# First full raw-Bass version of the layer: normalisation, gated FFN and grouped causal attention, with split-float32r matmuls and hand-placed semaphores on five engines

A Trainium2 kernel in raw Bass, reviewed for correctness before it was run.

## The reference

~~~python
import numpy as np
import jax
import jax.numpy as jnp
def _softmax(x, axis=-1):
    return jax.nn.softmax(x, axis=axis)
def _gelu(x):
    return jax.nn.gelu(x, approximate=True)
def _silu(x):
    return jax.nn.silu(x)
def _sigmoid(x):
    return jax.nn.sigmoid(x)
def _layernorm(x, axis=-1, eps=1e-05):
    m = jnp.mean(x, axis=axis, keepdims=True)
    v = jnp.var(x, axis=axis, keepdims=True)
    return (x - m) / jnp.sqrt(v + eps)
def _scatter_add(tgt, idx, src, axis=0):
    return tgt.at[idx].add(src)
def _segment_sum(src, seg, n):
    return jax.ops.segment_sum(src, seg, n)
kernel_name = 'mk_recurrent_d1_jaxref_r8_f6554f'
def setup_inputs(seed: int=0):
    np.random.seed(seed)
    _w = jnp.asarray
    def _L0_attn_setup():
        import jax, jax.numpy as jnp
        import numpy as np
        B, L, D = (2, 256, 256)
        H, G, E = (16, 4, 128)
        KV = H // G
        OUT = D
        key = jax.random.key(seed)
        ks = jax.random.split(key, 12)
        s_in = 1.0 / np.sqrt(D)
        s_o = 1.0 / np.sqrt(H * E)
        return {'x': jax.random.normal(ks[0], (B, L, D), jnp.float32), 'Wq': jax.random.normal(ks[1], (D, H * E), jnp.float32) * s_in, 'bq': jnp.zeros((H * E,), jnp.float32), 'Wk': jax.random.normal(ks[2], (D, KV * E), jnp.float32) * s_in, 'bk': jnp.zeros((KV * E,), jnp.float32), 'Wv': jax.random.normal(ks[3], (D, KV * E), jnp.float32) * s_in, 'bv': jnp.zeros((KV * E,), jnp.float32), 'Wo': jax.random.normal(ks[4], (H * E, OUT), jnp.float32) * s_o, 'bo': jnp.zeros((OUT,), jnp.float32), 'gamma': jnp.ones((OUT,), jnp.float32), 'beta': jnp.zeros((OUT,), jnp.float32)}
    _L0_attn_in = _L0_attn_setup()
    def _L0_ffn_setup():
        import jax, jax.numpy as jnp
        import numpy as np
        HIDDEN = 256
        INTER = 1024
        BATCH, LOCAL_SEQ = (2, 512)
        key = jax.random.key(seed)
        k1, k2, k3 = jax.random.split(key, 3)
        h_shard = jax.random.normal(k1, (BATCH, LOCAL_SEQ, HIDDEN), dtype=jnp.float32)
        w_gate_up = jax.random.normal(k2, (2 * INTER, HIDDEN), dtype=jnp.float32) * 0.02
        w_down = jax.random.normal(k3, (HIDDEN, INTER), dtype=jnp.float32) * 0.02
        return {'h_shard': h_shard, 'w_gate_up': w_gate_up, 'w_down': w_down}
    _L0_ffn_in = _L0_ffn_setup()
    _d = {'L0_attn_x': _L0_attn_in['x'], 'L0_attn_Wq': _L0_attn_in['Wq'], 'L0_attn_bq': _L0_attn_in['bq'], 'L0_attn_Wk': _L0_attn_in['Wk'], 'L0_attn_bk': _L0_attn_in['bk'], 'L0_attn_Wv': _L0_attn_in['Wv'], 'L0_attn_bv': _L0_attn_in['bv'], 'L0_attn_Wo': _L0_attn_in['Wo'], 'L0_attn_bo': _L0_attn_in['bo'], 'L0_attn_gamma': _L0_attn_in['gamma'], 'L0_attn_beta': _L0_attn_in['beta'], 'L0_ffn_w_gate_up': _L0_ffn_in['w_gate_up'], 'L0_ffn_w_down': _L0_ffn_in['w_down']}
    _x0 = _d['L0_attn_x']
    _d['L0_attn_x'] = jax.random.normal(jax.random.fold_in(jax.random.key(seed), 1), (4, 512, 256), dtype=_x0.dtype)
    del _x0
    return _d
def reference(L0_attn_x, L0_attn_Wq, L0_attn_bq, L0_attn_Wk, L0_attn_bk, L0_attn_Wv, L0_attn_bv, L0_attn_Wo, L0_attn_bo, L0_attn_gamma, L0_attn_beta, L0_ffn_w_gate_up, L0_ffn_w_down):
    def _L0_attn_ref(x, Wq, bq, Wk, bk, Wv, bv, Wo, bo, gamma, beta):
        import jax, jax.numpy as jnp
        import numpy as np
        B, L, D = (2, 256, 256)
        H, G, E = (16, 4, 128)
        KV = H // G
        OUT = D
        b, l, _ = x.shape
        Q = (x @ Wq + bq).reshape(b, l, H, E)
        K = (x @ Wk + bk).reshape(b, l, KV, E)
        V = (x @ Wv + bv).reshape(b, l, KV, E)
        K = jnp.broadcast_to(K[:, :, None, :, :], (b, l, G, KV, E)).reshape(b, l, H, E)
        V = jnp.broadcast_to(V[:, :, None, :, :], (b, l, G, KV, E)).reshape(b, l, H, E)
        scores = jnp.einsum('blhe,bmhe->bhlm', Q, K) / np.sqrt(E).astype(np.float32)
        mask = jnp.triu(jnp.ones((l, l), jnp.float32), k=1) * -1000000000.0
        attn = jax.nn.softmax(scores + mask[None, None, :, :], axis=-1)
        ctx = jnp.einsum('bhlm,bmhe->blhe', attn, V).reshape(b, l, H * E)
        y = jax.nn.gelu(ctx @ Wo + bo, approximate=False)
        r = x + y
        mu = jnp.mean(r, axis=-1, keepdims=True)
        var = jnp.var(r, axis=-1, keepdims=True)
        return (r - mu) * jax.lax.rsqrt(var + 1e-05) * gamma + beta
    def _L0_ffn_ref(h_shard, w_gate_up, w_down):
        import jax, jax.numpy as jnp
        import numpy as np
        HIDDEN = 256
        INTER = 1024
        BATCH, LOCAL_SEQ = (2, 512)
        batch, local_seq, hidden = h_shard.shape
        gate_up = jnp.einsum('bsh,oh->bso', h_shard, w_gate_up)
        gate, up = jnp.split(gate_up, 2, axis=-1)
        h = jax.nn.silu(gate) * up
        out = jnp.einsum('bsi,hi->bsh', h, w_down)
        return out
    x = L0_attn_x
    xn = _layernorm(x, axis=-1)
    s = _L0_attn_ref(xn, L0_attn_Wq, L0_attn_bq, L0_attn_Wk, L0_attn_bk, L0_attn_Wv, L0_attn_bv, L0_attn_Wo, L0_attn_bo, L0_attn_gamma, L0_attn_beta)
    g = _silu(_L0_ffn_ref(xn, L0_ffn_w_gate_up, L0_ffn_w_down))
    x = x + s * g
    return x
_drawn_inputs = setup_inputs
def setup_inputs(seed=0):
    import zlib
    import numpy as np
    out = dict(_drawn_inputs(seed))
    spreads = {'L0_attn_bq': (0.0, 0.8),
     'L0_attn_bk': (0.0, 0.8),
     'L0_attn_bv': (0.0, 0.8),
     'L0_attn_bo': (0.0, 0.8),
     'L0_attn_gamma': (1.0, 0.6),
     'L0_attn_beta': (0.0, 0.8)}
    factors = {'L0_attn_Wq': 8.0,
     'L0_attn_Wk': 8.0,
     'L0_attn_Wv': 8.0,
     'L0_attn_Wo': 8.0,
     'L0_ffn_w_gate_up': 2.798}
    for name, (base, spread) in spreads.items():
        noise = np.random.default_rng([zlib.crc32(name.encode()), seed]).standard_normal(out[name].shape)
        drawn = base * np.exp(spread * noise) if base else spread * noise
        out[name] = jnp.asarray(drawn.astype(out[name].dtype))
    for name, factor in factors.items():
        out[name] = (out[name] * factor).astype(out[name].dtype)
    return out
~~~

## The kernel

A first version; none has passed the check yet.

The kernel computes the whole layer on one core. It normalises x, builds a transposed copy, runs the gated FFN into a DRAM scratch, then runs causal grouped-query attention with exact GELU, a second normalisation and the gated residual. Each matmul operand is split into a float32r high and low part, and three passes recover near-float32 accuracy. Weights stream through two raw slots, with ScalarE making the high parts and VectorE or GpSimd the low parts. In attention, a static merged schedule interleaves projections and scores with transposes, value products and output products, so that TensorE stays busy.

~~~python
import math
from contextlib import ExitStack
import numpy as np
import concourse.bass as bass
from concourse import mybir
F32 = mybir.dt.float32
F32R = mybir.dt.float32r
ALU = mybir.AluOpType
ACT = mybir.ActivationFunctionType
P = 128
B, L, D = 4, 512, 256
H, KV, E = 16, 4, 128
G = H // KV
F = 1024
DC = D // P
FC = F // P
T = L // P
EPS = 1e-5
SCALE = 1.0 / math.sqrt(E)
MASK = -1e9 / SCALE
BIG = 3.0e38
PASSES = ((0, 1), (1, 0), (0, 0))
PIECE = 2048
RAW_SLOTS = 2
UNITS = KV * T
def kv_of(u):
    return u // T
def tile_of(u):
    return T - 1 - u % T
def main_steps():
    for u in range(UNITS):
        n = tile_of(u) + 1
        for j in range(n):
            yield ("t", u, j)
            if j == 0 and u:
                yield ("o", u - 1)
            if j:
                yield ("p", u, j - 1)
        yield ("p", u, n - 1)
    yield ("o", UNITS - 1)
def side_steps():
    for kv in range(KV):
        yield from (("k", kv), ("v", kv))
        yield ("q", kv, 0)
        yield ("w", kv)
        yield from (("q", kv, g) for g in range(1, G))
        for i in range(T):
            yield from (("s", kv * T + i, g) for g in range(G))
def cost(step):
    kind = step[0]
    if kind in "kvq":
        return 3 * DC * L
    if kind == "w":
        return T * 2 * P
    if kind == "s":
        return 3 * max(2 * P, (tile_of(step[1]) + 1) * P)
    if kind == "t":
        return G * 2 * P
    if kind == "p":
        return 3 * G * P
    return 3 * G * D
LEAD = 5 * 3 * DC * L + T * 2 * P + 3 * DC * L + G * 3 * (L + (T - 1) * P)
def merged_steps():
    side = list(side_steps())
    main = list(main_steps())
    lead = LEAD
    side_all, main_all = sum(map(cost, side)), sum(map(cost, main[:main.index(("t", UNITS - 2, 0))]))
    out, done_side, done_main = [], 0, 0
    for m in main:
        while side and (done_side < lead + done_main * (side_all - lead) / main_all
                        or m[0] == "t" and ("s", m[1], G - 1) in side):
            out.append(side.pop(0))
            done_side += cost(out[-1])
        out.append(m)
        done_main += cost(m)
    return out
STEPS = merged_steps()
PROJ_OF_KV = 3 + G
PROJ_ALL = KV * PROJ_OF_KV
PROJ_INDEX = {s: n for n, s in enumerate(s for s in STEPS if s[0] in "kvwq")}
PAIR_INDEX = {s[1:]: n for n, s in enumerate(s for s in STEPS if s[0] == "t")}
PAIRS = len(PAIR_INDEX)
SCORES_ALL = UNITS * G
for _u in range(UNITS):
    assert STEPS.index(("s", _u, G - 1)) < STEPS.index(("t", _u, 0))
    assert _u < T or STEPS.index(("t", _u - T, tile_of(_u))) < STEPS.index(("s", _u, 0))
def build(nc, x, wq, wk, wv, wo, wgu, wd, bqkv, rows, ident_in, mask_in, g_scratch, out):
    ctx = ExitStack()
    def sb(name, shape, dt=F32, stack=ctx):
        return stack.enter_context(nc.sbuf_tensor(name, shape, dt))
    def pb(name, shape, stack=ctx):
        return stack.enter_context(nc.psum_tensor(name, shape, F32))
    def sem(name):
        return ctx.enter_context(nc.semaphore(name))
    def pair(name, shape, stack=ctx):
        return [sb(f"{name}_{part}", shape, F32R, stack) for part in ("hi", "lo")]
    def f32(ap):
        return ap.bitcast(F32)
    x_v = x.rearrange("b (t p) d -> b p t d", p=P)
    out_v = out.rearrange("b (t p) d -> b p t d", p=P)
    g_v = g_scratch.rearrange("b (t p) d -> b p t d", p=P)
    wq_s = pair("wq", [P, DC, H * E])
    wk_s = pair("wk", [P, DC, KV * E])
    wv_s = pair("wv", [P, DC, KV * E])
    wo_s = pair("wo", [P, H, D])
    xnT = pair("xnT", [P, DC, B * L])
    norm = sb("norm", [P, B, T, 2])
    bias = sb("bias", [P, H + 2 * KV])
    rowc = sb("rowc", [P, 3, D])
    ident = sb("ident", [P, P])
    mask = sb("mask", [P, L])
    neghalf = sb("neghalf", [P, T])
    bo_row, gamma_row, beta_row = (rowc[:, i, :] for i in range(3))
    early = ExitStack()
    wgu_s = pair("wgu", [P, DC, 2 * F], early)
    wd_s = pair("wd", [P, FC, D], early)
    raw = [sb(f"raw{i}", [P, PIECE], F32, early) for i in range(RAW_SLOTS)]
    first = ExitStack()
    x_all = sb("x_all", [P, B, T, D], F32, first)
    xn = sb("xn", [P, T, D], F32, first)
    stats1 = sb("stats1", [P, T, 6], F32, first)
    mv1 = sb("mv1", [P, T, 2], F32, first)
    ve1 = sb("ve1", [P, T], F32, first)
    first.close()
    gate = sb("gate", [P, 2, L], F32, early)
    hid = sb("hid", [P, L], F32, early)
    hidT = [pair(f"hidT{i}", [P, L], early) for i in range(2)]
    g_out = sb("g_out", [P, T, D], F32, early)
    early.close()
    qT = [pair(f"qT{g}", [P, L]) for g in range(G)]
    kT = pair("kT", [P, L])
    vT = sb("vT", [P, L])
    v_s = [pair(f"v{i}", [P, T, E]) for i in range(2)]
    probs = [sb(f"probs{t}", [P, G, (t + 1) * P]) for t in range(T)]
    PT_SLOTS = 3
    pT = [pair(f"pT{i}", [P, G * P]) for i in range(PT_SLOTS)]
    cT = pair("cT", [P, G * P])
    y = sb("y", [P, T, D])
    least = sb("least", [P, UNITS, G])
    total = sb("total", [P, UNITS, G])
    inv = sb("inv", [P, UNITS, G])
    x_b = sb("x_b", [P, T, D])
    g_b = sb("g_b", [P, T, D])
    xn_b = sb("xn_b", [P, T, D])
    res = sb("res", [P, T, D])
    stats3 = sb("stats3", [P, T, 6])
    mv3 = sb("mv3", [P, T, 2])
    ve3 = sb("ve3", [P, T])
    rstd3 = sb("rstd3", [P, T])
    bank = [pb(f"bank{i}", [P, 4, P]) for i in range(4)]
    down_ps = pb("down_ps", [P, T, L])
    flat = [b[:].rearrange("p a n -> p (a n)") for b in bank]
    xT_ps = flat[0:2]
    gate_ps, up_ps = flat[0:2], flat[2:4]
    scores_ps = flat[0:2]
    probsT_ps = flat[2:4]
    proj_ps = [down_ps[:, 0, :], down_ps[:, 1, :]]
    ctx_ps = down_ps[:, 2, :]
    y_ps = down_ps[:, 3, 0:D]
    x_in, const_in = sem("x_in"), sem("const_in")
    raw_in = [sem(f"raw_in{i}") for i in range(RAW_SLOTS)]
    raw_hi, raw_split = sem("raw_hi"), sem("raw_split")
    stats_done, aggr_done, var_made, rstd_made = sem("stats_done"), sem("aggr_done"), sem("var_made"), sem("rstd_made")
    norm_kept, xn_made, xT_done, xT_hi, xT_split = sem("norm_kept"), sem("xn_made"), sem("xT_done"), sem("xT_hi"), sem("xT_split")
    gate_done, up_done, gate_silu, hid_made, hid_hi, hid_split = (
        sem("gate_done"), sem("up_done"), sem("gate_silu"), sem("hid_made"), sem("hid_hi"), sem("hid_split"))
    down_done, g_made, g_stored = sem("down_done"), sem("g_made"), sem("g_stored")
    proj_done, proj_hi, proj_split = sem("proj_done"), sem("proj_hi"), sem("proj_split")
    scores_done, masked, exp_done, inv_made, probs_made = (
        sem("scores_done"), sem("masked"), sem("exp_done"), sem("inv_made"), sem("probs_made"))
    probsT_done, probsT_hi, probsT_split = sem("probsT_done"), sem("probsT_hi"), sem("probsT_split")
    ctx_done, ctx_hi, ctx_split = sem("ctx_done"), sem("ctx_hi"), sem("ctx_split")
    y_done, y_added = sem("y_done"), sem("y_added")
    x_b_in, g_b_in, xn_b_made, gelu_done, res_made = (
        sem("x_b_in"), sem("g_b_in"), sem("xn_b_made"), sem("gelu_done"), sem("res_made"))
    stats3_done, aggr3_done, var3_made, rstd3_made, z_made, out_made, out_stored, pool_chain = (
        sem("stats3_done"), sem("aggr3_done"), sem("var3_made"), sem("rstd3_made"), sem("z_made"),
        sem("out_made"), sem("out_stored"), sem("pool_chain"))
    consts_set = sem("consts_set")
    wgu_v = wgu.rearrange("(c p) (g n) -> p c g n", p=P, g=2)
    wd_v = wd.rearrange("(c p) n -> p c n", p=P)
    wq_v = wq.rearrange("(c p) n -> p c n", p=P)
    wk_v = wk.rearrange("(c p) n -> p c n", p=P)
    wv_v = wv.rearrange("(c p) n -> p c n", p=P)
    wo_v = wo.rearrange("(h p) n -> p h n", p=P)
    half = F // 2
    pieces = []
    def gate_up_cols(w, lo, c):
        return w[:, c, :].rearrange("p (g n) -> p g n", g=2)[:, :, lo:lo + half]
    for lo in (0, half):
        pieces.append([(wgu_v[:, c, :, lo:lo + half], (c * 2 * half, 2 * half, 2),
                        [gate_up_cols(w, lo, c) for w in wgu_s]) for c in range(DC)])
    pieces.append([(wd_v, (0, FC * D, FC), [w[:, :, :] for w in wd_s])])
    pieces.append([(wk_v, (0, DC * KV * E, DC), [w[:, :, :] for w in wk_s]),
                   (wv_v, (DC * KV * E, DC * KV * E, DC), [w[:, :, :] for w in wv_s])])
    for c in range(DC):
        pieces.append([(wq_v[:, c:c + 1, :], (0, H * E, 1), [w[:, c:c + 1, :] for w in wq_s])])
    for i in range(2):
        hs = slice(i * H // 2, (i + 1) * H // 2)
        pieces.append([(wo_v[:, hs, :], (0, H // 2 * D, H // 2), [w[:, hs, :] for w in wo_s])])
    FFN_PIECES = 3
    FFN_PARTS = sum(len(p) for p in pieces[:FFN_PIECES])
    ALL_PARTS = sum(len(p) for p in pieces)
    def raw_view(k, at):
        start, width, n = at
        return raw[k % RAW_SLOTS][:, start:start + width].rearrange("p (a n) -> p a n", a=n)
    def parts():
        n = 0
        for k, piece in enumerate(pieces):
            for _, at, dst in piece:
                yield n, k, at, dst
                n += 1
    def landed(eng, k):
        eng.wait_ge(raw_in[k % RAW_SLOTS], 16 * len(pieces[k]) + 16 * sum(
            len(pieces[i]) for i in range(k % RAW_SLOTS, k, RAW_SLOTS)))
    block = ctx.enter_context(nc.Block())
    @block.sync
    def _(sp):
        for b in range(B):
            sp.dma_start(x_all[:, b], x_v[b]).then_inc(x_in, 16)
        sp.dma_start(ident[:], ident_in).then_inc(const_in, 16)
        done_parts = 0
        for k, piece in enumerate(pieces):
            if k >= RAW_SLOTS:
                done_parts += len(pieces[k - RAW_SLOTS])
                sp.wait_ge(raw_split, done_parts)
            for src, at, _ in piece:
                sp.dma_start(raw_view(k, at), src).then_inc(raw_in[k % RAW_SLOTS], 16)
            if k == 0:
                sp.dma_start(mask[:], mask_in).then_inc(const_in, 16)
                sp.dma_start(bias[:], bqkv).then_inc(const_in, 16)
                sp.dma_start(rowc[:], rows).then_inc(const_in, 16)
        for b in range(B):
            sp.wait_ge(g_made, b + 1)
            sp.dma_start(g_v[b], g_out[:]).then_inc(g_stored, 16)
        sp.wait_ge(g_stored, 16 * B)
        sp.wait_ge(down_done, B)
        for b in range(B):
            sp.dma_start(x_b[:], x_v[b]).then_inc(x_b_in, 16)
            sp.dma_start(g_b[:], g_v[b]).then_inc(g_b_in, 16)
            sp.wait_ge(out_made, b + 1)
            sp.dma_start(out_v[b], res[:]).then_inc(out_stored, 16)
            sp.wait_ge(out_stored, 16 * b + 16)
    @block.gpsimd
    def _(pool):
        nc.gpsimd.memset(neghalf[:], -0.5).then_inc(pool_chain, 1)
        pool.wait_ge(pool_chain, 1)
        with pool.Fori(0, B) as b:
            pool.wait_ge(var_made, b + 1)
            nc.gpsimd.tensor_tensor(mv1[:, :, 1], ve1[:], neghalf[:], ALU.pow).then_inc(rstd_made, 1)
        for n, k, at, (hi, lo) in parts():
            if k >= FFN_PIECES:
                pool.wait_ge(raw_hi, n + 1)
                nc.gpsimd.tensor_tensor(lo, raw_view(k, at), f32(hi), ALU.subtract).then_inc(raw_split, 1)
        with pool.Fori(0, B) as b:
            chain = 0
            for step in STEPS:
                if step[0] == "s":
                    _, u, g = step
                    n = u * G + g
                    pool.wait_ge(inv_made, b * SCORES_ALL + n + 1)
                    p = probs[tile_of(u)][:, g, :]
                    nc.gpsimd.tensor_tensor(p, p, inv[:, u, g:g + 1].to_broadcast([P, (tile_of(u) + 1) * P]),
                                            ALU.mult).then_inc(probs_made, 1)
            pool.wait_ge(gelu_done, b + 1)
            pool.wait_ge(xn_b_made, b + 1)
            nc.gpsimd.tensor_tensor(res[:], res[:], xn_b[:], ALU.add).then_inc(res_made, 1)
            pool.wait_ge(var3_made, b + 1)
            nc.gpsimd.tensor_tensor(rstd3[:], ve3[:], neghalf[:], ALU.pow).then_inc(rstd3_made, 1)
            pool.wait_ge(z_made, b + 1)
            pool.wait_ge(g_b_in, 16 * b + 16)
            def over_tiles(row):
                return row.rearrange("p (a n) -> p a n", a=1).to_broadcast([P, T, D])
            for other, op in ((over_tiles(gamma_row), ALU.mult), (over_tiles(beta_row), ALU.add),
                              (g_b[:], ALU.mult)):
                nc.gpsimd.tensor_tensor(res[:], res[:], other, op).then_inc(pool_chain, 1)
                chain += 1
                pool.wait_ge(pool_chain, b * 3 + 1 + chain)
            nc.gpsimd.tensor_tensor(res[:], res[:], x_b[:], ALU.add).then_inc(out_made, 1)
    @block.scalar
    def _(act):
        def weight_hi(n, k, at, hi):
            landed(act, k)
            nc.scalar.activation(hi, raw_view(k, at), ACT.Copy).then_inc(raw_hi, 1)
        with act.Fori(0, B) as b:
            for c in range(DC):
                act.wait_ge(xT_done, b * DC + c + 1)
                nc.scalar.activation(xnT[0][:, c, bass.ds(b * L, L)], xT_ps[c], ACT.Copy).then_inc(xT_hi, 1)
        for n, k, at, (hi, lo) in parts():
            weight_hi(n, k, at, hi) if k < FFN_PIECES else None
        def chunk(b, c):
            act.wait_ge(gate_done, b * FC + c + 1)
            nc.scalar.activation(gate[:, c % 2], gate_ps[c % 2], ACT.Silu).then_inc(gate_silu, 1)
            act.wait_ge(hid_made, b * FC + c + 1)
            nc.scalar.activation(hidT[c % 2][0][:], hid[:], ACT.Copy).then_inc(hid_hi, 1)
        for n, k, at, (hi, lo) in parts():
            weight_hi(n, k, at, hi) if k >= FFN_PIECES else None
        with act.Fori(0, B) as b:
            for c in range(FC):
                chunk(b, c)
            act.wait_ge(down_done, b + 1)
            nc.scalar.activation(g_out[:], down_ps[:, :, 0:D], ACT.Silu).then_inc(g_made, 1)
            act.wait_ge(g_stored, 16 * b + 16)
        with act.Fori(0, B) as b:
            for step in STEPS:
                if step[0] in "kwq":
                    n = PROJ_INDEX[step]
                    kv = step[1]
                    act.wait_ge(proj_done, b * PROJ_ALL + n + 1)
                    if step[0] == "k":
                        nc.scalar.activation(kT[0][:], proj_ps[n % 2], ACT.Identity,
                                             bias=bias[:, H + kv:H + kv + 1]).then_inc(proj_hi, 1)
                    elif step[0] == "q":
                        h = step[2] * KV + kv
                        nc.scalar.activation(qT[step[2]][0][:], proj_ps[n % 2], ACT.Identity,
                                             bias=bias[:, h:h + 1]).then_inc(proj_hi, 1)
                    else:
                        nc.scalar.activation(v_s[kv % 2][0][:].rearrange("p t e -> p (t e)"), proj_ps[n % 2],
                                             ACT.Copy).then_inc(proj_hi, 1)
                elif step[0] == "s":
                    _, u, g = step
                    n = u * G + g
                    p = probs[tile_of(u)][:, g, :]
                    act.wait_ge(masked, b * SCORES_ALL + n + 1)
                    nc.scalar.activation(p, p, ACT.Exp, bias=least[:, u, g:g + 1], scale=-1.0,
                                         accum_out=total[:, u, g:g + 1]).then_inc(exp_done, 1)
                elif step[0] == "t":
                    r = PAIR_INDEX[step[1:]]
                    act.wait_ge(probsT_done, b * PAIRS + r + 1)
                    nc.scalar.activation(pT[r % PT_SLOTS][0][:], probsT_ps[r % 2], ACT.Copy).then_inc(probsT_hi, 1)
                elif step[0] == "p" and step[2] == tile_of(step[1]):
                    act.wait_ge(ctx_done, b * UNITS + step[1] + 1)
                    nc.scalar.activation(cT[0][:], ctx_ps, ACT.Copy).then_inc(ctx_hi, 1)
            act.wait_ge(y_added, b * UNITS + UNITS)
            nc.scalar.activation(res[:], y[:], ACT.Gelu).then_inc(gelu_done, 1)
    @block.vector
    def _(dve):
        dve.wait_ge(x_in, 16 * B)
        with dve.Fori(0, B) as b:
            for t in range(T):
                last = nc.vector.bn_stats(stats1[:, t, :], x_all[:, bass.ds(b, 1), t, :])
            last.then_inc(stats_done, 1)
            dve.wait_ge(stats_done, b + 1)
            dve.wait_ge(x_in, 16 * B)
            for t in range(T):
                last = nc.vector.bn_aggr(mv1[:, t, :], stats1[:, t, :])
            last.then_inc(aggr_done, 1)
            dve.wait_ge(aggr_done, b + 1)
            nc.vector.tensor_scalar(ve1[:], mv1[:, :, 1], EPS, None, ALU.add).then_inc(var_made, 1)
            dve.wait_ge(rstd_made, b + 1)
            nc.vector.tensor_copy(norm[:, bass.ds(b, 1)], mv1[:].rearrange("p (a t) k -> p a t k", a=1)).then_inc(norm_kept, 1)
            for t in range(T):
                last = nc.vector.tensor_scalar(xn[:, t, :], x_all[:, bass.ds(b, 1), t, :], mv1[:, t, 0:1],
                                               mv1[:, t, 1:2], ALU.subtract, ALU.mult)
            last.then_inc(xn_made, 1)
            for c in range(DC):
                dve.wait_ge(xT_hi, b * DC + c + 1)
                part = [w[:, c, bass.ds(b * L, L)] for w in xnT]
                nc.vector.tensor_tensor(part[1], xT_ps[c], f32(part[0]), ALU.subtract).then_inc(xT_split, 1)
        for n, k, at, (hi, lo) in parts():
            if k < FFN_PIECES:
                dve.wait_ge(raw_hi, n + 1)
                nc.vector.tensor_tensor(lo, raw_view(k, at), f32(hi), ALU.subtract).then_inc(raw_split, 1)
        with dve.Fori(0, B) as b:
            for c in range(FC):
                dve.wait_ge(up_done, b * FC + c + 1)
                dve.wait_ge(gate_silu, b * FC + c + 1)
                nc.vector.tensor_tensor(hid[:], gate[:, c % 2], up_ps[c % 2], ALU.mult).then_inc(hid_made, 1)
                dve.wait_ge(hid_hi, b * FC + c + 1)
                nc.vector.tensor_tensor(hidT[c % 2][1][:], hid[:], f32(hidT[c % 2][0][:]),
                                        ALU.subtract).then_inc(hid_split, 1)
        def low_part(step, b):
            if step[0] == "t":
                r = PAIR_INDEX[step[1:]]
                dve.wait_ge(probsT_hi, b * PAIRS + r + 1)
                hi, lo = pT[r % PT_SLOTS]
                nc.vector.tensor_tensor(lo[:], probsT_ps[r % 2], f32(hi[:]), ALU.subtract).then_inc(probsT_split, 1)
            elif step[0] == "s":
                _, u, g = step
                dve.wait_ge(exp_done, b * SCORES_ALL + u * G + g + 1)
                nc.vector.reciprocal(inv[:, u, g:g + 1], total[:, u, g:g + 1]).then_inc(inv_made, 1)
            elif step[0] in "kwq":
                n = PROJ_INDEX[step]
                kv = step[1]
                dve.wait_ge(proj_hi, b * (PROJ_ALL - KV) + n + 1 - PROJ_V_BEFORE[n])
                if step[0] == "w":
                    hi, lo = (w[:].rearrange("p t e -> p (t e)") for w in v_s[kv % 2])
                    nc.vector.tensor_tensor(lo, proj_ps[n % 2], f32(hi), ALU.subtract).then_inc(proj_split, 1)
                else:
                    h = H + kv if step[0] == "k" else step[2] * KV + kv
                    hi, lo = kT if step[0] == "k" else qT[step[2]]
                    nc.vector.scalar_tensor_tensor(lo[:], proj_ps[n % 2], bias[:, h:h + 1], f32(hi[:]),
                                                   ALU.add, ALU.subtract).then_inc(proj_split, 1)
            else:
                dve.wait_ge(ctx_hi, b * UNITS + step[1] + 1)
                hi, lo = cT
                nc.vector.tensor_tensor(lo[:], ctx_ps, f32(hi[:]), ALU.subtract).then_inc(ctx_split, 1)
        with dve.Fori(0, B) as b:
            owed = None
            for step in STEPS:
                if step[0] != "s" and owed:
                    low_part(owed, b)
                    owed = None
                if step[0] == "s":
                    _, u, g = step
                    t = tile_of(u)
                    n = u * G + g
                    dve.wait_ge(scores_done, b * SCORES_ALL + n + 1)
                    dve.wait_ge(const_in, 64)
                    nc.vector.tensor_tensor_reduce(
                        out=probs[t][:, g, :], in0=scores_ps[n % 2][:, 0:(t + 1) * P],
                        in1=mask[:, (T - 1 - t) * P:], scale=-SCALE, scalar=BIG, op0=ALU.add, op1=ALU.min,
                        accum_out=least[:, u, g:g + 1]).then_inc(masked, 1)
                    if owed:
                        low_part(owed, b)
                    owed = step
                elif step[0] == "v":
                    n = PROJ_INDEX[step]
                    dve.wait_ge(proj_done, b * PROJ_ALL + n + 1)
                    h = H + KV + step[1]
                    nc.vector.tensor_scalar(vT[:], proj_ps[n % 2], bias[:, h:h + 1], None,
                                            ALU.add).then_inc(proj_split, 1)
                elif step[0] == "o":
                    u = step[1]
                    t = tile_of(u)
                    dve.wait_ge(y_done, b * UNITS + u + 1)
                    base = bo_row if kv_of(u) == 0 else y[:, t, :]
                    nc.vector.tensor_tensor(y[:, t, :], y_ps, base, ALU.add).then_inc(y_added, 1)
                elif step[0] == "p":
                    if step[2] == tile_of(step[1]):
                        owed = step
                else:
                    owed = step
            dve.wait_ge(x_b_in, 16 * b + 16)
            for t in range(T):
                last = nc.vector.tensor_scalar(xn_b[:, t, :], x_b[:, t, :], norm[:, bass.ds(b, 1), t, 0],
                                               norm[:, bass.ds(b, 1), t, 1], ALU.subtract, ALU.mult)
            last.then_inc(xn_b_made, 1)
            dve.wait_ge(res_made, b + 1)
            for t in range(T):
                last = nc.vector.bn_stats(stats3[:, t, :], res[:, t, :])
            last.then_inc(stats3_done, 1)
            dve.wait_ge(stats3_done, b + 1)
            dve.wait_ge(const_in, 64)
            for t in range(T):
                last = nc.vector.bn_aggr(mv3[:, t, :], stats3[:, t, :])
            last.then_inc(aggr3_done, 1)
            dve.wait_ge(aggr3_done, b + 1)
            nc.vector.tensor_scalar(ve3[:], mv3[:, :, 1], EPS, None, ALU.add).then_inc(var3_made, 1)
            dve.wait_ge(rstd3_made, b + 1)
            for t in range(T):
                last = nc.vector.tensor_scalar(res[:, t, :], res[:, t, :], mv3[:, t, 0:1], rstd3[:, t:t + 1],
                                               ALU.subtract, ALU.mult)
            last.then_inc(z_made, 1)
    @block.tensor
    def _(pe):
        def product(dst, left, right, first, last):
            for i, (a, c) in enumerate(PASSES):
                ins = nc.tensor.matmul(dst, left[a], right[c], start=first and i == 0,
                                       stop=last and i == len(PASSES) - 1)
            return ins
        pe.wait_ge(const_in, 64)
        with pe.Fori(0, B) as b:
            pe.wait_ge(xn_made, b + 1)
            for c in range(DC):
                for t in range(T):
                    last = nc.tensor.transpose(xT_ps[c][:, t * P:(t + 1) * P], xn[:, t, c * P:(c + 1) * P], ident[:])
                last.then_inc(xT_done, 1)
            pe.wait_ge(xT_split, b * DC + DC)
        def gate_up(b, c):
            if c >= 2:
                pe.wait_ge(hid_made, b * FC + c - 1)
            for i, (ps, done) in enumerate(((gate_ps, gate_done), (up_ps, up_done))):
                at = i * F + c * P
                for k in range(DC):
                    last = product(ps[c % 2], [w[:, k, at:at + P] for w in wgu_s],
                                   [w[:, k, bass.ds(b * L, L)] for w in xnT], k == 0, k == DC - 1)
                last.then_inc(done, 1)
        def down(b, c):
            pe.wait_ge(hid_split, b * FC + c + 1)
            for t in range(T):
                last = product(down_ps[:, t, 0:D], [w[:, t * P:(t + 1) * P] for w in hidT[c % 2]],
                               [w[:, c, :] for w in wd_s], c == 0, c == FC - 1)
            return last
        pe.wait_ge(raw_split, FFN_PARTS)
        with pe.Fori(0, B) as b:
            for c in range(FC):
                gate_up(b, c)
                if c:
                    down(b, c - 1)
            down(b, FC - 1).then_inc(down_done, 1)
        def project(b, step):
            kind, kv = step[0], step[1]
            n = PROJ_INDEX[step]
            if n >= 2:
                pe.wait_ge(proj_split, b * PROJ_ALL + n - 1)
            if kind == "w":
                pe.wait_ge(proj_split, b * PROJ_ALL + PROJ_INDEX[("v", kv)] + 1)
                for j in range(T):
                    last = nc.tensor.transpose(proj_ps[n % 2][:, j * P:(j + 1) * P], vT[:, j * P:(j + 1) * P], ident[:])
            else:
                w_s = {"k": wk_s, "v": wv_s, "q": wq_s}[kind]
                at = (step[2] * KV + kv if kind == "q" else kv) * E
                for c in range(DC):
                    last = product(proj_ps[n % 2], [w[:, c, at:at + E] for w in w_s],
                                   [w[:, c, bass.ds(b * L, L)] for w in xnT], c == 0, c == DC - 1)
            last.then_inc(proj_done, 1)
        def scores(b, u, g):
            n = u * G + g
            t = tile_of(u)
            pe.wait_ge(proj_split, b * PROJ_ALL + PROJ_INDEX[("q", kv_of(u), g)] + 1)
            if n >= 2:
                pe.wait_ge(masked, b * SCORES_ALL + n - 1)
            width = max(2, t + 1) * P
            product(scores_ps[n % 2][:, 0:width], [w[:, t * P:(t + 1) * P] for w in qT[g]],
                    [w[:, 0:width] for w in kT], True, True).then_inc(scores_done, 1)
        def transposes(b, u, j):
            r = PAIR_INDEX[(u, j)]
            if j == 0:
                pe.wait_ge(probs_made, b * SCORES_ALL + (u + 1) * G)
            if r >= 2:
                pe.wait_ge(probsT_split, b * PAIRS + r - 1)
            for g in range(G):
                last = nc.tensor.transpose(probsT_ps[r % 2][:, g * P:(g + 1) * P],
                                           probs[tile_of(u)][:, g, j * P:(j + 1) * P], ident[:])
            last.then_inc(probsT_done, 1)
        def values(b, u, j):
            r = PAIR_INDEX[(u, j)]
            pe.wait_ge(probsT_split, b * PAIRS + r + 1)
            if j == 0:
                pe.wait_ge(proj_split, b * PROJ_ALL + PROJ_INDEX[("w", kv_of(u))] + 1)
                if u:
                    pe.wait_ge(ctx_split, b * UNITS + u)
            last = product(ctx_ps, [w[:, j, :] for w in v_s[kv_of(u) % 2]], [w[:] for w in pT[r % PT_SLOTS]],
                           j == 0, j == tile_of(u))
            if j == tile_of(u):
                last.then_inc(ctx_done, 1)
        def output(b, u):
            pe.wait_ge(ctx_split, b * UNITS + u + 1)
            if u:
                pe.wait_ge(y_added, b * UNITS + u)
            for g in range(G):
                last = product(y_ps, [w[:, g * P:(g + 1) * P] for w in cT], [w[:, g * KV + kv_of(u), :] for w in wo_s],
                               g == 0, g == G - 1)
            last.then_inc(y_done, 1)
        pe.wait_ge(raw_split, ALL_PARTS)
        pe.wait_ge(g_made, B)
        with pe.Fori(0, B) as b:
            for step in STEPS:
                if step[0] in "kvwq":
                    project(b, step)
                elif step[0] == "s":
                    scores(b, *step[1:])
                elif step[0] == "t":
                    transposes(b, *step[1:])
                elif step[0] == "p":
                    values(b, *step[1:])
                else:
                    output(b, step[1])
    ctx.close()
PROJ_V_BEFORE = [sum(s[0] == "v" and PROJ_INDEX[s] < n for s in PROJ_INDEX) for n in range(PROJ_ALL)]
def kernel(**inputs):
    import concourse.bacc as bacc
    from concourse.bass_utils import run_bass_kernel_spmd
    def get(name):
        return np.asarray(inputs["L0_" + name])
    def by_head(a):
        return a.reshape(-1, E).T
    keys = np.arange(P)
    mask = np.zeros((P, L), np.float32)
    mask[:, L - P:] = np.where(keys[None, :] > keys[:, None], np.float32(MASK), np.float32(0))
    arrays = {
        "x": get("attn_x"),
        "wq": get("attn_Wq"),
        "wk": get("attn_Wk"),
        "wv": get("attn_Wv"),
        "wo": get("attn_Wo"),
        "wgu": get("ffn_w_gate_up").T,
        "wd": get("ffn_w_down").T,
        "bqkv": np.concatenate([by_head(get("attn_bq")), by_head(get("attn_bk")), by_head(get("attn_bv"))], axis=1),
        "rows": np.broadcast_to(np.stack([get("attn_bo"), get("attn_gamma"), get("attn_beta")]), (P, 3, D)),
        "ident": np.eye(P, dtype=np.float32),
        "mask": mask,
    }
    arrays = {f"in_{k}": np.ascontiguousarray(v) for k, v in arrays.items()}
    nc = bacc.Bacc("TRN2", target_bir_lowering=False, num_devices=1)
    args = [nc.dram_tensor(k, a.shape, F32, kind="ExternalInput").ap() for k, a in arrays.items()]
    g_scratch = nc.dram_tensor("g_scratch", (B, L, D), F32, kind="Internal").ap()
    out = nc.dram_tensor("out", (B, L, D), F32, kind="ExternalOutput").ap()
    build(nc, *args, g_scratch, out)
    r = run_bass_kernel_spmd(nc, [arrays], core_ids=[0])
    return r.results[0]["out"]
~~~

## The check

The check is the build for the chip, then a run in the instruction-level simulator with its race detector on. The run must end, and the outputs must be finite and agree with the reference within bounds. The ways it can end:

A. it passes
B. a data race: two accesses to the same memory (SBUF, PSUM or DRAM) that nothing orders, a PSUM bank conflict among them
C. a semaphore race: a wait that different increments can meet, or an increment or clear that is not ordered with a wait and can change what the wait sees
D. deadlock or hang: instructions wait on each other for ever, whether the build finds the cycle, the simulator stops, or the run times out
E. NaN or inf turns up in an output or on the way
F. wrong values: finite, but they differ from the reference by more than the check allows
G. a read of memory that was never written or still holds another tile's data, or an access out of bounds
H. the build refuses the kernel: no space, an operand or instruction that the hardware rules do not allow, or a check of the builder such as low-precision accumulation
I. the chip stops the program with an error

## The review, before the run

**Space.** Persistent SBUF is about 120,560 bytes per partition. The peak is the attention set, about 209,552 of the about 212,800 usable. PSUM is exactly eight banks. It fits, with little to spare.

**Normalisation.** DVE waits `stats_done`, `aggr_done` and `rstd_made` before each dependent read. Rewriting `xn` is covered by `xT_hi`, which follows PE's transposes. The `xT_ps` banks are covered by `xT_split`. Safe.

**Weight streaming.** Parts per piece are 2, 2, 1, 2, 1, 1, 1, 1, so `FFN_PARTS` is 5 and `ALL_PARTS` is 11. `raw_in` is per slot and waited only at cumulative totals, so it is sound.

`raw_split` is different, because two engines increment it. DVE increments it for parts 0–4 (`if k < FFN_PIECES`) and GpSimd for parts 5–10 (`if k >= FFN_PIECES`). Three intermediate waits treat it as an ordered count:
- PE: `pe.wait_ge(raw_split, FFN_PARTS)`.
- SP before piece 4: at least 5.
- SP before piece 5: at least 7.

GpSimd part 5 needs `raw_hi >= 6`, hence ACT's `landed(3)`, hence SP's load of piece 3. That load waits only for `raw_split >= 4`, which is DVE parts 0–3. ACT goes from part 4 to part 5 without waiting for DVE, so nothing orders DVE's part 4 before GpSimd's part 5.

The value 5 can therefore be {0,1,2,3,4} or {0,1,2,3,5}. In the second case PE could use `wd_s` low before it is written, and SP could overwrite `raw[0]` while DVE still reads it. In likely timing DVE wins: about 2.3 us for part 4, against an ACT copy plus a GpSimd subtract of about 3 us. That is timing, not order.

**FFN.** Gate and up bank reuse is covered by `hid_made` for chunk c−2. `hidT[c % 2]` is rewritten only after `up_done(c)`, which follows `down(c-2)` on PE. `down_ps` is reread safely, because the next `down(·,0)` depends on a later ACT instruction. `g_out` is protected by `g_stored`.

**Overlays.** Attention tensors reuse the FFN, raw and gate regions. PE waits for `ALL_PARTS` and `g_made`. SP waits for `g_stored` and `down_done` before `x_b`. `xn_b` overlaps `g_out`, but DVE reaches it through `x_b_in`. Safe.

**Attention counts.** There are 28 projections per trip. `proj_hi` gives 24, and `PROJ_V_BEFORE` corrects the DVE wait. There are 64 scores, 40 transpose groups and 16 units. The side-schedule costs put `w(kv+2)` after the last value product of `kv`, so two `v_s` slots suffice. Three `pT` slots suffice because values through r−2 precede transpose r. The `owed` deferral makes no cycle: PE never needs an owed low part before the score that follows it.

**End of a trip.** `res` is stored by `sp.dma_start(out_v[b], res[:])`, and only SP waits on `out_stored`. In the next trip ACT writes `res` with Gelu after `act.wait_ge(y_added, ...)`. DVE's `x_b_in` wait, the first path from SP, comes after its last `y_added`. So the DMA's read of `res` and the next Gelu write have no ordering edge, though they are separated by a whole attention trip in time. This is a second real fault, a write-after-read race. It first arises in trip 1, long after the weight-streaming waits.

**PSUM flags.** Each accumulation group has its own bank. Several transposes share one bank, but the Trainium skill's PSUM page says packed transposes are harmless because nothing accumulates. No vector operation takes two PSUM inputs.

**Numerics.** Mask sign, `scale=-SCALE` with a minimum, exp with `least` as bias, head mapping `g*KV+kv`, bias order and exact Gelu all match the reference. Dropping only low×low leaves a small error.

**Build doubts.** `bass.ds(b, 1)` leaves a size-1 dimension on the `tensor_scalar` and `bn_stats` inputs. This is probably accepted.

**Least trusted place:** `raw_split`, shared by DVE and GpSimd and waited on at 5. It is reached well before the `res` hazard.

A 8%, B 32%, C 46%, D 2%, E 1%, F 3%, G 1%, H 6%, I 1%.

Forecast: C

## The result

The version failed with a semaphore race.

~~~text
SemaphoreRace: SP (I-70) waits for semaphore $105 raw_split >= 5, which can be met by DVE (I-1234) (incremented it to 5) and also by Pool (I-123) (incremented it to 6): on hardware the wait may pass after either.
~~~

## The repair

A later version passed the same check. Against the failing version:

~~~diff
--- before.py
+++ after.py
@@ -123,7 +123,7 @@
     ve1 = sb("ve1", [P, T], F32, first)
     first.close()
     gate = sb("gate", [P, 2, L], F32, early)
-    hid = sb("hid", [P, L], F32, early)
+    hid = sb("hid", [P, 2, L], F32, early)
     hidT = [pair(f"hidT{i}", [P, L], early) for i in range(2)]
     g_out = sb("g_out", [P, T, D], F32, early)
     early.close()
@@ -159,7 +159,7 @@
     y_ps = down_ps[:, 3, 0:D]
     x_in, const_in = sem("x_in"), sem("const_in")
     raw_in = [sem(f"raw_in{i}") for i in range(RAW_SLOTS)]
-    raw_hi, raw_split = sem("raw_hi"), sem("raw_split")
+    raw_hi, ffn_split, attn_split = sem("raw_hi"), sem("ffn_split"), sem("attn_split")
     stats_done, aggr_done, var_made, rstd_made = sem("stats_done"), sem("aggr_done"), sem("var_made"), sem("rstd_made")
     norm_kept, xn_made, xT_done, xT_hi, xT_split = sem("norm_kept"), sem("xn_made"), sem("xT_done"), sem("xT_hi"), sem("xT_split")
     gate_done, up_done, gate_silu, hid_made, hid_hi, hid_split = (
@@ -223,7 +223,10 @@
         for k, piece in enumerate(pieces):
             if k >= RAW_SLOTS:
                 done_parts += len(pieces[k - RAW_SLOTS])
-                sp.wait_ge(raw_split, done_parts)
+                if k - RAW_SLOTS < FFN_PIECES:
+                    sp.wait_ge(ffn_split, done_parts)
+                else:
+                    sp.wait_ge(attn_split, done_parts - FFN_PARTS)
             for src, at, _ in piece:
                 sp.dma_start(raw_view(k, at), src).then_inc(raw_in[k % RAW_SLOTS], 16)
             if k == 0:
@@ -251,7 +254,7 @@
         for n, k, at, (hi, lo) in parts():
             if k >= FFN_PIECES:
                 pool.wait_ge(raw_hi, n + 1)
-                nc.gpsimd.tensor_tensor(lo, raw_view(k, at), f32(hi), ALU.subtract).then_inc(raw_split, 1)
+                nc.gpsimd.tensor_tensor(lo, raw_view(k, at), f32(hi), ALU.subtract).then_inc(attn_split, 1)
         with pool.Fori(0, B) as b:
             chain = 0
             for step in STEPS:
@@ -292,7 +295,7 @@
             act.wait_ge(gate_done, b * FC + c + 1)
             nc.scalar.activation(gate[:, c % 2], gate_ps[c % 2], ACT.Silu).then_inc(gate_silu, 1)
             act.wait_ge(hid_made, b * FC + c + 1)
-            nc.scalar.activation(hidT[c % 2][0][:], hid[:], ACT.Copy).then_inc(hid_hi, 1)
+            nc.scalar.activation(hidT[c % 2][0][:], hid[:, c % 2], ACT.Copy).then_inc(hid_hi, 1)
         for n, k, at, (hi, lo) in parts():
             weight_hi(n, k, at, hi) if k >= FFN_PIECES else None
         with act.Fori(0, B) as b:
@@ -331,22 +334,24 @@
                 elif step[0] == "p" and step[2] == tile_of(step[1]):
                     act.wait_ge(ctx_done, b * UNITS + step[1] + 1)
                     nc.scalar.activation(cT[0][:], ctx_ps, ACT.Copy).then_inc(ctx_hi, 1)
+            act.wait_ge(x_b_in, 16 * b + 16)
             act.wait_ge(y_added, b * UNITS + UNITS)
             nc.scalar.activation(res[:], y[:], ACT.Gelu).then_inc(gelu_done, 1)
     @block.vector
     def _(dve):
         dve.wait_ge(x_in, 16 * B)
+        dve.wait_ge(const_in, 64)
         with dve.Fori(0, B) as b:
             for t in range(T):
                 last = nc.vector.bn_stats(stats1[:, t, :], x_all[:, bass.ds(b, 1), t, :])
             last.then_inc(stats_done, 1)
             dve.wait_ge(stats_done, b + 1)
-            dve.wait_ge(x_in, 16 * B)
+            nc.vector.memset(ve1[:], EPS)
             for t in range(T):
                 last = nc.vector.bn_aggr(mv1[:, t, :], stats1[:, t, :])
             last.then_inc(aggr_done, 1)
             dve.wait_ge(aggr_done, b + 1)
-            nc.vector.tensor_scalar(ve1[:], mv1[:, :, 1], EPS, None, ALU.add).then_inc(var_made, 1)
+            nc.vector.tensor_tensor(ve1[:], mv1[:, :, 1], ve1[:], ALU.add).then_inc(var_made, 1)
             dve.wait_ge(rstd_made, b + 1)
             nc.vector.tensor_copy(norm[:, bass.ds(b, 1)], mv1[:].rearrange("p (a t) k -> p a t k", a=1)).then_inc(norm_kept, 1)
             for t in range(T):
@@ -360,14 +365,14 @@
         for n, k, at, (hi, lo) in parts():
             if k < FFN_PIECES:
                 dve.wait_ge(raw_hi, n + 1)
-                nc.vector.tensor_tensor(lo, raw_view(k, at), f32(hi), ALU.subtract).then_inc(raw_split, 1)
+                nc.vector.tensor_tensor(lo, raw_view(k, at), f32(hi), ALU.subtract).then_inc(ffn_split, 1)
         with dve.Fori(0, B) as b:
             for c in range(FC):
                 dve.wait_ge(up_done, b * FC + c + 1)
                 dve.wait_ge(gate_silu, b * FC + c + 1)
-                nc.vector.tensor_tensor(hid[:], gate[:, c % 2], up_ps[c % 2], ALU.mult).then_inc(hid_made, 1)
+                nc.vector.tensor_tensor(hid[:, c % 2], gate[:, c % 2], up_ps[c % 2], ALU.mult).then_inc(hid_made, 1)
                 dve.wait_ge(hid_hi, b * FC + c + 1)
-                nc.vector.tensor_tensor(hidT[c % 2][1][:], hid[:], f32(hidT[c % 2][0][:]),
+                nc.vector.tensor_tensor(hidT[c % 2][1][:], hid[:, c % 2], f32(hidT[c % 2][0][:]),
                                         ALU.subtract).then_inc(hid_split, 1)
         def low_part(step, b):
             if step[0] == "t":
@@ -398,21 +403,21 @@
         with dve.Fori(0, B) as b:
             owed = None
             for step in STEPS:
-                if step[0] != "s" and owed:
+                if step[0] == "s":
+                    dve.wait_ge(scores_done, b * SCORES_ALL + step[1] * G + step[2] + 1)
+                    if not owed:
+                        nc.vector.memset(total[:, step[1], step[2]:step[2] + 1], 0.0)
+                if owed:
                     low_part(owed, b)
                     owed = None
                 if step[0] == "s":
                     _, u, g = step
                     t = tile_of(u)
                     n = u * G + g
-                    dve.wait_ge(scores_done, b * SCORES_ALL + n + 1)
-                    dve.wait_ge(const_in, 64)
                     nc.vector.tensor_tensor_reduce(
                         out=probs[t][:, g, :], in0=scores_ps[n % 2][:, 0:(t + 1) * P],
                         in1=mask[:, (T - 1 - t) * P:], scale=-SCALE, scalar=BIG, op0=ALU.add, op1=ALU.min,
                         accum_out=least[:, u, g:g + 1]).then_inc(masked, 1)
-                    if owed:
-                        low_part(owed, b)
                     owed = step
                 elif step[0] == "v":
                     n = PROJ_INDEX[step]
@@ -441,12 +446,12 @@
                 last = nc.vector.bn_stats(stats3[:, t, :], res[:, t, :])
             last.then_inc(stats3_done, 1)
             dve.wait_ge(stats3_done, b + 1)
-            dve.wait_ge(const_in, 64)
+            nc.vector.memset(ve3[:], EPS)
             for t in range(T):
                 last = nc.vector.bn_aggr(mv3[:, t, :], stats3[:, t, :])
             last.then_inc(aggr3_done, 1)
             dve.wait_ge(aggr3_done, b + 1)
-            nc.vector.tensor_scalar(ve3[:], mv3[:, :, 1], EPS, None, ALU.add).then_inc(var3_made, 1)
+            nc.vector.tensor_tensor(ve3[:], mv3[:, :, 1], ve3[:], ALU.add).then_inc(var3_made, 1)
             dve.wait_ge(rstd3_made, b + 1)
             for t in range(T):
                 last = nc.vector.tensor_scalar(res[:, t, :], res[:, t, :], mv3[:, t, 0:1], rstd3[:, t:t + 1],
@@ -482,7 +487,7 @@
                 last = product(down_ps[:, t, 0:D], [w[:, t * P:(t + 1) * P] for w in hidT[c % 2]],
                                [w[:, c, :] for w in wd_s], c == 0, c == FC - 1)
             return last
-        pe.wait_ge(raw_split, FFN_PARTS)
+        pe.wait_ge(ffn_split, FFN_PARTS)
         with pe.Fori(0, B) as b:
             for c in range(FC):
                 gate_up(b, c)
@@ -543,7 +548,7 @@
                 last = product(y_ps, [w[:, g * P:(g + 1) * P] for w in cT], [w[:, g * KV + kv_of(u), :] for w in wo_s],
                                g == 0, g == G - 1)
             last.then_inc(y_done, 1)
-        pe.wait_ge(raw_split, ALL_PARTS)
+        pe.wait_ge(attn_split, ALL_PARTS - FFN_PARTS)
         pe.wait_ge(g_made, B)
         with pe.Fori(0, B) as b:
             for step in STEPS:
~~~

## Which parts matter

Each of these was run through the same check:

- only the part of the repair at lines 339 to 349 (from `with dve.Fori(0, B) as b:`) of the failing version: failed with a semaphore race, as before
- only the part of the repair at lines 408 to 444 (from `dve.wait_ge(scores_done, b * SCORES_ALL + n + 1)`) of the failing version: failed with a semaphore race, as before
- the repair without its part at lines 339 to 349 (from `with dve.Fori(0, B) as b:`) of the failing version: passed the check
- the repair without its part at lines 408 to 444 (from `dve.wait_ge(scores_done, b * SCORES_ALL + n + 1)`) of the failing version: read memory that it had not written, or went out of bounds ("RuntimeError: Attempt to read data for sbuf tensor ve3 (id: 77) accessed memory that's uninitialized")

## Why

**The fault.** One semaphore, `raw_split`, counts finished low parts of the weights, and two engines increment it. VectorE does so in the loop under `if k < FFN_PIECES:`, GpSimd in the loop under `if k >= FFN_PIECES:`. The pieces hold 2, 2, 1, 2, 1, 1, 1 and 1 parts. VectorE therefore makes five increments (parts 0 to 4) and GpSimd six (parts 5 to 10).

SP runs `sp.wait_ge(raw_split, done_parts)` before it reloads a raw slot. Before pieces 2, 3 and 4 the bound is 2, 4 and 5. The only SP wait at 5 is the one before piece 4, which goes into `raw[0]`. That slot holds piece 2, the down weights, which VectorE reads for part 4.

**How the message arises.**
- SP may load piece 3 at `raw_split >= 4`. GpSimd cannot have incremented yet, so this means parts 0 to 3.
- ScalarE makes the high parts of 4 and 5 one after the other and does not wait for VectorE between them.
- GpSimd's part 5 waits only for `raw_hi` at 6. VectorE's part 4 waits only for `raw_hi` at 5.

Nothing orders these two subtractions. In the simulated run VectorE's part 4 brought the count to 5 and GpSimd's part 5 brought it to 6. In the other order GpSimd would bring it to 5. SP could then overwrite `raw[0]` under VectorE's read.

PE's `pe.wait_ge(raw_split, FFN_PARTS)`, also at 5, has the same ambiguity. By reading, it does not expose the low part of `wd_s`: `down` also waits for `hid_split`, which VectorE increments only after part 4 in its own order. The message names only the SP wait.

**What removes it.** The repair splits the semaphore. VectorE alone increments `ffn_split`, and GpSimd alone increments `attn_split`.
- SP waits on `ffn_split` for 2, 4 and 5, then on `attn_split` for 2, 3 and 4.
- PE waits for `ffn_split` at 5 and later `attn_split` at 6.

Each count now comes from one in-order engine, so a value names a definite set of finished parts. This cures the missing order rather than quieting the check. The split alone was not run. It is the only edit that touches the named semaphore.

**What the runs rule out.**
- The edits at lines 339 to 349 (the `ve1` memset and add, with the nearby wait changes) failed as before on their own, and the repair passes without them. They are neither enough for the pass nor needed for it.
- The edits at lines 408 to 444, alone, also failed as before.
- Leaving out lines 408 to 444 gives an uninitialised read of `ve3`. Those lines hold `nc.vector.memset(ve3[:], EPS)`. The kept edit further down makes `tensor_tensor` read `ve3`, so leaving the memset out explains that failure. It does not show that the original `tensor_scalar` form was wrong.

**What is not settled.** No run takes the two-slot `hid` or the new `act.wait_ge(x_b_in, 16 * b + 16)` out of the repair.

By reading, the second orders trip b's Gelu write of `res` after the previous trip's store: SP issues the trip's `x_b` load only after `out_stored`. The failing code has no such edge, and whether the checker would have reported that race is not run.

Single-slot `hid` appears ordered by `hid_hi` against ScalarE's read. Whether doubling it, or moving `low_part` before the reduce, was needed to pass is also not run.

## On a chip

Harm is possible on a chip: with VectorE's part 4 late, SP could overwrite `raw[0]` under its read, which would spoil the low part of the down weights. This rests on the code and on the Trainium skill's page "Trainium Architecture — The Big Picture", which says the engines run in parallel and synchronise only through semaphores. How often the timing would allow it is shown by nothing.

## The review in hindsight

The review was right in letter and, for SP's wait, in cause. The deciding step was to ask which engine makes each increment of `raw_split`, and then to trace part 5 back through `raw_hi`, `landed(3)` and SP's wait at 4. That gave "nothing orders DVE's part 4 before GpSimd's part 5", with the two possible sets for the value 5. The tool's message states the same pair for SP's wait.

It also kept timing apart from order: it judged that VectorE probably wins and still counted the wait as faulty.

One small flaw is its list of "Three intermediate waits". If part 4 stays late, GpSimd's own increments can also carry the count past SP's later waits at 8 and 9, before pieces 6 and 7, so those were ambiguous too. Another is its claim that PE could use `wd_s` low before it is written: `down` waits for `hid_split`, which VectorE increments after part 4, and parts 0 to 3 are in either set.

Its second claim, the unordered reuse of `res`, fits the wait the repair adds before the Gelu. No run isolates it.

## What to carry to other kernels

When two engines increment one semaphore, list for every intermediate wait which sets of increments can reach its value; if more than one set can, the wait does not name finished work. Give each producing compute engine its own semaphore and wait on each count separately, as the repair does. Likely timing between the producers is no ordering: here VectorE came first in the simulated run and the check still refused the kernel.
